# A change to a kernel

A Trainium2 kernel in raw Bass. Each change is traced through the code before it is run; then its result is given, and at the end why.

## The inputs

From the reference program:

~~~python
kernel_name = 'mk_xattn_ffn_d2_seqx_r8_65f710'
~~~

The reference program's inputs, by name, type and shape:

~~~text
x: float32 [64, 128, 128]
ctx_1024: float32 [64, 77, 128]
L0_xattn_Wq: float32 [128, 128]
L0_xattn_bq: float32 [128]
L0_xattn_Wk: float32 [128, 128]
L0_xattn_bk: float32 [128]
L0_xattn_Wv: float32 [128, 128]
L0_xattn_bv: float32 [128]
L0_xattn_Wo: float32 [128, 128]
L0_xattn_bo: float32 [128]
L0_ffn_norm1_w: float32 [128]
L0_ffn_norm2_w: float32 [128]
L0_ffn_Wq: float32 [128, 128]
L0_ffn_Wdkv: float32 [64, 128]
L0_ffn_Wuk: float32 [128, 64]
L0_ffn_Wuv: float32 [128, 64]
L0_ffn_Wo: float32 [128, 128]
L0_ffn_ln_g: float32 [64]
L0_ffn_ln_b: float32 [64]
L0_ffn_gate_w: float32 [4, 128]
L0_ffn_gate_b: float32 [4]
L0_ffn_W1: float32 [4, 512, 128]
L0_ffn_b1: float32 [4, 512]
L0_ffn_W2: float32 [4, 128, 512]
L0_ffn_b2: float32 [4, 128]
L1_xattn_Wq: float32 [128, 512]
L1_xattn_Wk: float32 [128, 512]
L1_xattn_Wv: float32 [128, 512]
L1_xattn_Wo: float32 [512, 128]
L1_xattn_bo: float32 [128]
L1_ffn_router_w: float32 [8, 128]
L1_ffn_expert_w1: float32 [8, 512, 128]
L1_ffn_expert_w2: float32 [8, 128, 512]
~~~

## The kernel

This version passes the check below. Parts that the changes do not touch are left out, as marked.

~~~python
import numpy as np
from contextlib import ExitStack
import concourse.bass as bass
from concourse import mybir
F32 = mybir.dt.float32
F16 = mybir.dt.float16
BF16 = mybir.dt.bfloat16
U16 = mybir.dt.uint16
ALU = mybir.AluOpType
ACT = mybir.ActivationFunctionType
AX = mybir.AxisListType
P = 128
D = 128
NB = 64
KC = 77
GB = 4
NG = NB // GB
TG = GB * P
H = 16
HD = D // H
HQ = 4
WH_ = 8
# ... lines 23 to 26 left out
FC = FF // P
# ... lines 28 to 30 left out
SPLIT_COLS = [
    ("ctx", NB * KC),
    ("a_q", D), ("a_k", D), ("a_v", D), ("a_o", D), ("a_bo", D),
    ("m_q", D), ("m_qs", D), ("m_kv", LAT), ("m_k", D), ("m_ks", D), ("m_v", D), ("m_o", D),
    ("w_q", WHID), ("w_k", WHID), ("w_v", WHID), ("w_o", WHID), ("w_bo", D),
    ("gate", E0), ("gate_b", E0), ("router", E1), ("b2", E0 * D),
# ... lines 37 to 48 left out
def lin(g, mult, add=0):
    i, c = g
    return mult * c + add if i is None else i * (2 * mult) + (mult * c + add)
# ... lines 52 to 55 left out
def wait(engine, semaphore, value):
    if isinstance(value, int) and value <= 0:
        return
    engine.wait_ge(semaphore, value)
# ... lines 60 to 69 left out
class Parts:
    def __init__(self, hi, lo):
        self.hi, self.lo = hi, lo
    def of(self, name, start, width, rows=P):
        a = OFF[name] + start
        return self.hi[:rows, bass.ds(a, width)], self.lo[:rows, bass.ds(a, width)]
def product(pe, out, left, right, first=True, last=True, check=True):
    (lh, ll), (rh, rl) = left, right
    kw = {} if check else {"skip_group_check": True}
    pe.matmul(out, lh, rh, start=first, stop=False, **kw)
    pe.matmul(out, lh, rl, start=False, stop=False, **kw)
    return pe.matmul(out, ll, rh, start=False, stop=last, **kw)
def split_columns(nc, src, n_cols, hi, lo):
    n = n_cols // CH
    with ExitStack() as ctx:
# ... lines 85 to 95 left out
        def _(act):
            for c in range(n):
                act.wait_ge(loaded[c % 2], 16 * (c // 2 + 1))
                act.activation(hi[:, c * CH:(c + 1) * CH], stage[:, c % 2, :], ACT.Copy).then_inc(hi_done, 1)
# ... lines 100 to 112 left out
def narrow_attention(nc, c, X, Y, latent):
    W, SM = c["parts"], c["small"]
# ... lines 115 to 118 left out
    with ExitStack() as ctx:
        def sb(name, shape, dt):
            return ctx.enter_context(nc.sbuf_tensor(f"{tag}_{name}", shape, dt))
# ... lines 122 to 125 left out
        Qd = sb("Qd", [P, 2, HQ, HQ, TG], F16)
        Ks = sb("Ks", [P, 2, HQ, GB * NK], F16)
        qh, ql = sb("qh", [P, TG], F16), sb("ql", [P, TG], F16)
        kh, kl = sb("kh", [P, GB * NK], F16), sb("kl", [P, GB * NK], F16)
# ... lines 130 to 132 left out
        xn = sb("xn", [P, GB, D], F32)
        xh, xl = sb("xh", [P, TG], F16), sb("xl", [P, TG], F16)
        mx = sb("mx", [P, H], F32)
        ng = sb("ng", [P, H], F16)
        mT = sb("mT", [P, 2, P], F16)
# ... lines 138 to 140 left out
        On = sb("On", [P, D], F32)
        oh, ol = sb("oh", [P, P], F16), sb("ol", [P, P], F16)
        if latent:
            sq, ms = sb("sq", [P, D], F32), sb("ms", [P, GB], F32)
# ... lines 145 to 150 left out
            lh, ll = sb("lh", [LAT, TG], F16), sb("ll", [LAT, TG], F16)
        pM = pb("pM", [P, H // 2, P])
        pS = pb("pS", [P, H // 2, P])
        pV = pb("pV", [P, HQ, P])
        pO = pb("pO", [P, 512])
        pP = pb("pP", [P, 512])
        pT = pb("pT", [P, 512])
        pTh = pT[:, 0:P // 2].bitcast(F16)
# ... lines 159 to 169 left out
        oh_done, ol_done, wo_ready, res_done = sem("oh_done"), sem("ol_done"), sem("wo_ready"), sem("res_done")
# ... lines 171 to 186 left out
        def slot(b, half, g, nxt, nxt2):
# ... lines 188 to 190 left out
            return (what, shift(g, 1), 1) if what and nxt else (None, None, 0)
# ... lines 192 to 194 left out
        def walk(engine, begin, step, finish):
            begin()
            groups(engine, lambda g, p, nxt, nxt2: [step(g, p, b, nxt, nxt2) for b in range(GB)])
# ... lines 198 to 204 left out
        def _(pe):
            pe.wait_ge(zeroed, 8)
            def project(what, g, p):
# ... lines 208 to 213 left out
                elif what in ("q", "qs"):
                    wait(pe, evac, use(g, "x") + 1)
                    mm = product(pe, pP[:, :TG], W.of(f"{tag}_{what}", 0, D), (xh[:], xl[:]))
                elif what in ("k", "ks") and not latent:
                    mm = product(pe, pP[:, :GB * KC], W.of("a_k", 0, D), W.of("ctx", lin(g, GB * KC), GB * KC))
                elif what in ("k", "ks"):
                    pe.wait_ge(lat_lo, lin(g, 1, 1))
                    mm = product(pe, pP[:, :TG], W.of(f"m_{what}", 0, D, LAT), (lh[:], ll[:]))
                elif what == "v":
                    for b in range(GB):
                        if latent:
                            s = slice(b * P, (b + 1) * P)
                            mm = product(pe, pP[:, s], (lh[:, s], ll[:, s]), W.of("m_v", 0, D, LAT))
                        else:
                            mm = product(pe, pP[:KC, b * P:(b + 1) * P], W.of("ctx", lin(g, GB * KC, b * KC), KC),
                                         W.of("a_v", 0, D))
                elif what == "lat":
                    wait(pe, evac, use(g, "x") + 1)
                    for b in range(GB):
                        s = slice(b * P, (b + 1) * P)
                        mm = product(pe, pP[:, b * LAT:(b + 1) * LAT], (xh[:, s], xl[:, s]), W.of("m_kv", 0, LAT))
# ... lines 235 to 257 left out
            def scores(g, p, b, half):
                wait(pe, exp_done, lin(g, 2 * GB, 2 * b + half))
                if half == 0:
                    pe.wait_ge(mt_kept, lin(g, GB, b + 1))
                for gg in range(2):
                    hg = 2 * half + gg
                    pe.matmul(pS[:NK, 4 * gg:4 * gg + 4, :], Ks[:, p, hg, b * NK:(b + 1) * NK],
                              Qd[:, p, hg, :, b * P:(b + 1) * P], start=True, stop=False, skip_group_check=True)
                    if latent:
                        pe.matmul(pS[:, 4 * gg:4 * gg + 4, :], c["id16"][:].bitcast(BF16), c["maskS"][:].bitcast(BF16), start=False, stop=False,
                                  skip_group_check=True)
                    for j in range(HQ):
                        mm = pe.matmul(pS[:NK, 4 * gg + j, :], c["sel"][:, HQ * hg + j, :NK], mT[:, b % 2, :],
                                       start=False, stop=(j == HQ - 1), skip_group_check=True)
                mm.then_inc(s_ready, 1)
            def values(g, p, b):
# ... lines 274 to 277 left out
                for hg in range(HQ):
                    for j in range(HQ):
                        h = HQ * hg + j
                        mm = pe.matmul(pV[32 * j:32 * j + HD + 1, hg, :], V[:NK, p, b, h, :], PT[:NK, b % 2, h, :],
                                       start=True, stop=True)
                mm.then_inc(pv_ready, 1)
            def turn_heads(g, b):
                pe.wait_ge(os_kept, lin(g, GB, b + 1))
                wait(pe, res_done, lin(g, GB, b))
# ... lines 287 to 289 left out
            def turn_output(g, b):
                pe.wait_ge(on_done, lin(g, GB, b + 1))
                pe.transpose(pO[:, :P], On[:], c["ident"][:]).then_inc(t2_ready, 1)
            def project_output(g, b):
                pe.wait_ge(oh_done, lin(g, GB, b + 1))
                pe.wait_ge(ol_done, lin(g, GB, b + 1))
                if latent:
                    mm = product(pe, pO[:, :D], (oh[:], ol[:]), W.of("m_o", 0, D))
                else:
                    product(pe, pO[:, :D], (oh[:], ol[:]), W.of("a_o", 0, D), last=False)
                    bh, bl = W.of("a_bo", 0, D)
                    pe.matmul(pO[:, :D], c["row0"][:], bh, start=False, stop=False)
                    mm = pe.matmul(pO[:, :D], c["row0"][:], bl, start=False, stop=True)
                mm.then_inc(wo_ready, 1)
# ... lines 304 to 308 left out
            def step(g, p, b, nxt, nxt2):
                gn, pn, bn = (g, p, b + 1) if b < GB - 1 else (shift(g, 1), 1 - p, 0)
                gp, pp, bp = (g, p, b - 1) if b else (shift(g, -1), 1 - p, GB - 1)
                more = nxt or b < GB - 1
                before = b > 0 or not is_first(g)
                max_transpose(g, p, b)
                what, gw, far = slot(b, 0, g, nxt, nxt2)
# ... lines 316 to 321 left out
                scores(g, p, b, 0)
# ... lines 323 to 326 left out
                what, gw, far = slot(b, 1, g, nxt, nxt2)
                if what:
                    project(what, gw, None)
                if before:
                    turn_output(gp, bp)
                scores(g, p, b, 1)
                if before:
                    project_output(gp, bp)
            def finish():
# ... lines 336 to 338 left out
                turn_output(g, GB - 1)
                project_output(g, GB - 1)
            walk(pe, begin, step, finish)
        @block.scalar
        def _(act):
            def part(what, g):
                u = use(g, what)
                if what == "x":
                    act.wait_ge(used, u + 1)
                    if latent:
                        act.activation(xh[:], pP[:, :TG], ACT.Copy, scale=SM("n1")).then_inc(hi_made, 1)
                    else:
                        act.activation(xh[:], pP[:, :TG], ACT.Copy).then_inc(hi_made, 1)
# ... lines 352 to 356 left out
                elif what in ("qs", "ks"):
# ... lines 358 to 360 left out
                    act.activation(dst[:], t1[:], ACT.Copy).then_inc(hi_made, 1)
                elif what == "latT":
                    act.wait_ge(evac, u + 1)
                    act.activation(lh[:], lt[:], ACT.Copy).then_inc(hi_made, 1)
# ... lines 365 to 377 left out
            def keep_heads(g, b):
                act.wait_ge(pv_ready, lin(g, GB, b + 1))
                wait(act, t1_ready, lin(g, GB, b))
                act.activation(Os[:], pV[:], ACT.Copy).then_inc(os_kept, 1)
            def output_hi(g, b):
                act.wait_ge(t2_ready, lin(g, GB, b + 1))
                wait(act, wo_ready, lin(g, GB, b))
                if latent:
                    act.activation(oh[:], pO[:, :P], ACT.Copy).then_inc(oh_done, 1)
                else:
                    act.activation(oh[:], pO[:, :P], ACT.Identity, bias=SM("bv")).then_inc(oh_done, 1)
# ... lines 389 to 396 left out
            def step(g, p, b, nxt, nxt2):
                gp, pp, bp = (g, p, b - 1) if b else (shift(g, -1), 1 - p, GB - 1)
                before = b > 0 or not is_first(g)
                what, gw, far = slot(b, 0, g, nxt, nxt2)
# ... lines 401 to 407 left out
                what, gw, far = slot(b, 1, g, nxt, nxt2)
                if what:
                    part(what, gw)
                if before:
                    output_hi(gp, bp)
                exps(g, p, b, 1)
            def finish():
                g = (None, NG - 1)
                keep_heads(g, GB - 1)
                output_hi(g, GB - 1)
            walk(act, begin, step, finish)
        @block.vector
        def _(dve):
# ... lines 421 to 519 left out
            def output_lo(g, b):
                dve.wait_ge(oh_done, lin(g, GB, b + 1))
                if latent:
                    dve.tensor_tensor(ol[:], pO[:, :P], oh[:], ALU.subtract).then_inc(ol_done, 1)
                else:
                    dve.scalar_tensor_tensor(ol[:], pO[:, :P], SM("bv"), oh[:], ALU.add,
                                             ALU.subtract).then_inc(ol_done, 1)
            def residual(g, b):
                n = bass.ds(lin(g, GB, b), 1)
                dve.wait_ge(wo_ready, lin(g, GB, b + 1))
                R = Y if latent else X
                dve.tensor_tensor(R[:, n, :], pO[:, :D].rearrange("p (o d) -> p o d", o=1), R[:, n, :],
                                  ALU.add).then_inc(res_done, 1)
            def begin():
# ... lines 534 to 538 left out
                dve.memset(pV[:], 0.0).then_inc(zeroed, 1)
# ... lines 540 to 552 left out
            def step(g, p, b, nxt, nxt2):
                gn, pn, bn = (g, p, b + 1) if b < GB - 1 else (shift(g, 1), 1 - p, 0)
                gp, pp, bp = (g, p, b - 1) if b else (shift(g, -1), 1 - p, GB - 1)
                more = nxt or b < GB - 1
# ... lines 557 to 560 left out
                what, gw, far = slot(b, 0, g, nxt, nxt2)
# ... lines 562 to 574 left out
                what, gw, far = slot(b, 1, g, nxt, nxt2)
                if what:
                    part(what, gw, (p + far) % 2)
                if before:
                    output_lo(gp, bp)
                    residual(gp, bp)
            def finish():
                g = (None, NG - 1)
                divide(g, GB - 1)
                output_lo(g, GB - 1)
                residual(g, GB - 1)
            walk(dve, begin, step, finish)
        @block.gpsimd
        def _(pool):
# ... lines 589 to 603 left out
            def squares(g):
                root(g, lambda: pool.wait_ge(sq_done, lin(g, GB, GB)), own_count(g, "squares"), ms[:], rr[:],
                     1.0 / D, RMS_EPS, rv[:], ms_done)
# ... lines 607 to 624 left out
                    latents(g)
            def begin():
                if not latent:
                    rows((None, 0))
                    rows((None, 1))
                    return
                for what, k in start:
                    if what == "x":
                        rows((None, k))
                        squares((None, k))
                    rope(what, (None, k))
            def step(g, p, b, nxt, nxt2):
                if b == 0 and nxt2:
                    rows(shift(g, 2))
                if not latent:
                    return
                if b == 1 and nxt2:
                    squares(shift(g, 2))
                for half_ in (0, 1):
                    what, gw, far = slot(b, half_, g, nxt, nxt2)
                    if what:
                        rope(what, gw)
            walk(pool, begin, step, lambda: None)
        @block.sync
        def _(sp):
            sp.wait_ge(zeroed, 8)
            def stack(g, p, what):
                if what == "q":
                    sp.wait_ge(rope_lo, lin(g, 2, 1)) if latent else sp.wait_ge(evac, use(g, "q") + 1)
                else:
                    sp.wait_ge(rope_lo, lin(g, 2, 2)) if latent else sp.wait_ge(evac, use(g, "k") + 1)
                settle(sp, c)
                wait(sp, s_ready, lin(g, 2 * GB, -2 * GB))
                settle(sp, c)
                for j in range(HQ):
                    for r in range(3):
                        if what == "q":
                            src = (qh, qh, ql)[r]
                            dst = Qd[32 * j + HD * r:32 * j + HD * (r + 1), p, :, j, :]
                        else:
                            src = (kh, kl, kh)[r]
                            dst = Ks[32 * j + HD * r:32 * j + HD * (r + 1), p, :, :]
                        sp.dma_start(dst, src[32 * j:32 * j + 32, :]).then_inc(q_sent if what == "q" else k_sent, 16)
            def begin():
                stack((None, 0), 0, "q")
                stack((None, 0), 0, "k")
            def step(g, p, b, nxt, nxt2):
                if b == 0 and nxt:
                    stack(shift(g, 1), 1 - p, "q")
                    stack(shift(g, 1), 1 - p, "k")
            walk(sp, begin, step, lambda: None)
    if latent:
        add_rows(nc, X, Y)
def add_rows(nc, X, Y):
    with nc.semaphore("rows_added") as added, nc.Block() as block:
        @block.vector
        def _(dve):
            for n in range(0, NB, 8):
                last = dve.tensor_tensor(X[:, n:n + 8, :], X[:, n:n + 8, :], Y[:, n:n + 8, :], ALU.add)
            last.then_inc(added, 1)
            dve.wait_ge(added, 1)
def wide_attention(nc, c, X):
    W = c["parts"]
    HB = WH_ // 2
    with ExitStack() as ctx:
        def sb(name, shape, dt):
            return ctx.enter_context(nc.sbuf_tensor(f"w_{name}", shape, dt))
        def pb(name, shape, dt=F32):
            return ctx.enter_context(nc.psum_tensor(f"w_{name}", shape, dt))
        def sem(name):
            return ctx.enter_context(nc.semaphore(f"w_{name}"))
        stats, aggr = sb("stats", [P, GB, 6], F32), sb("aggr", [P, GB, 2], F32)
        var, rstd = sb("var", [P, GB], F32), sb("rstd", [P, GB], F32)
        xn = sb("xn", [P, GB, D], F32)
        xh, xl = sb("xh", [P, TG], F16), sb("xl", [P, TG], F16)
        Qh, Ql = sb("Qh", [P, 2, HB, TG], F16), sb("Ql", [P, 2, HB, TG], F16)
        Kh, Kl = sb("Kh", [P, 2, HB, 2, GB * KC], F16), sb("Kl", [P, 2, HB, 2, GB * KC], F16)
        V = sb("V", [P, 2, WH_, WD + 1], F32)
        mx = sb("mx", [P, WH_], F32)
        ng = sb("ng", [P, WH_], F16)
# ... lines 705 to 711 stand in the diff
        heads_out = pV[:, :, :HB * (WD + 1)].rearrange("p b (h d) -> p b h d", d=WD + 1)
        pP = pb("pP", [P, 512])
        pT = pb("pT", [P, 512])
        zeroed, x_norm, ln_st, ln_agg, ln_rstd = (sem("zeroed"), sem("x_norm"), sem("ln_st"), sem("ln_agg"),
                                                  sem("ln_rstd"))
        own, used, hi_made, evac = sem("own"), sem("used"), sem("hi_made"), sem("evac")
        v_kept = sem("v_kept")
        m_ready, m_max, neg, mt_ready, mt_kept = (sem("m_ready"), sem("m_max"), sem("neg"), sem("mt_ready"),
                                                  sem("mt_kept"))
        s_ready, exp_done, pv_ready, rec_done, o_done = (sem("s_ready"), sem("exp_done"), sem("pv_ready"),
                                                         sem("rec_done"), sem("o_done"))
        o_turned = sem("o_turned")
        oh_done, ol_done, wo_ready, res_done = sem("oh_done"), sem("ol_done"), sem("wo_ready"), sem("res_done")
        block = ctx.enter_context(nc.Block())
        LEAD, USES = 2 + 2 * HB, 3 * GB + 1
        def use(g, what, b=0):
            if is_start(g, what):
                return {"x": 0 if g[1] == 0 else LEAD - 1, "q": 1 + 2 * b, "k": 2 + 2 * b}[what]
            if what == "x":
                return lin(g, USES, LEAD - 2 * USES + 3 * GB)
            if what == "v":
                if g[0] is None and g[1] == NG - 1:
                    return LEAD + USES * (NG - 1) - 1 + b
                return lin(g, USES, LEAD + 3 * b + 2)
            return lin(g, USES, LEAD - USES + 3 * b + (what == "k"))
        def is_start(g, what):
            return g[0] is None and (what == "x" and g[1] < 2 or what in "qk" and g[1] == 0)
        def values_before(g, what, b):
            if is_start(g, what):
                return 0
            if what == "x":
                return lin(g, GB, -GB)
            return lin(g, GB, b) if what == "v" else lin(g, GB, b - GB)
        def by_vector(g, what, b=0):
            if is_start(g, what):
                return use(g, what, b) + 1
            if what == "x":
                return lin(g, 2 * GB + 1, LEAD - 2 * (2 * GB + 1) + 2 * GB + 1)
            if what == "v":
                if g[0] is None and g[1] == NG - 1:
                    return LEAD + (2 * GB + 1) * (NG - 1) - 1
                return lin(g, 2 * GB + 1, LEAD + 2 * b + 2)
            return lin(g, 2 * GB + 1, LEAD - (2 * GB + 1) + 2 * b + (what == "k") + 1)
        def earlier(g, b, by):
            if b >= by:
                return g, b - by
            return None if is_first(g) else (shift(g, -1), b - by + GB)
        def walk(engine, begin, step, finish):
            begin()
            groups(engine, lambda g, p, nxt, nxt2: [step(g, p, b, nxt, nxt2) for b in range(GB)])
            finish()
        start = [("x", 0, 0)] + [(w, 0, b) for b in range(HB) for w in "qk"] + [("x", 1, 0)]
        @block.tensor
        def _(pe):
            pe.wait_ge(zeroed, 4)
            def project(what, g, b):
                wait(pe, evac, by_vector(g, what, b) - (what != "v"))
                wait(pe, v_kept, values_before(g, what, b))
                if what == "x":
                    pe.wait_ge(x_norm, lin(g, GB, GB))
                    for t in range(GB):
                        mm = pe.transpose(pP[:, t * P:(t + 1) * P], xn[:, t, :], c["ident"][:])
                elif what == "q":
                    wait(pe, evac, by_vector(g, "x"))
                    mm = product(pe, pP[:, :TG], W.of("w_q", b * P, P), (xh[:], xl[:]))
                elif what == "k":
                    mm = product(pe, pP[:, :GB * KC], W.of("w_k", b * P, P), W.of("ctx", lin(g, GB * KC), GB * KC))
                else:
                    mm = product(pe, pP[:KC, :], W.of("ctx", lin(g, GB * KC, b * KC), KC), W.of("w_v", 0, WHID))
                mm.then_inc(used, 1)
            def maxima(g, p, b):
                wait(pe, m_max, lin(g, GB, b))
                if b == 0:
                    pe.wait_ge(evac, by_vector(g, "k", HB - 1))
                for k in range(HB):
                    mm = pe.matmul(pM[:, 2 * k:2 * k + 2, :KC], Qh[:, p, k, b * P:(b + 1) * P],
                                   Kh[:, p, k, :, b * KC:(b + 1) * KC], start=True, stop=True)
                mm.then_inc(m_ready, 1)
            def max_transpose(g, b):
                pe.wait_ge(neg, lin(g, GB, b + 1))
                wait(pe, res_done, lin(g, GB, b - 2))
                pe.transpose(pT[:, :P // 2].bitcast(F16)[:WH_, :], ng[:], c["ident16"][:]).then_inc(mt_ready, 1)
            def scores(g, p, b):
                wait(pe, exp_done, lin(g, GB, b))
                q, k = slice(b * P, (b + 1) * P), slice(b * KC, (b + 1) * KC)
# ... lines 797 to 802 stand in the diff
                                   start=False, stop=h % HB == HB - 1, skip_group_check=True)
                mm.then_inc(s_ready, 1)
            def values(g, b):
                pe.wait_ge(exp_done, lin(g, GB, b + 1))
                wait(pe, ol_done, lin(g, GB, b))
                pe.wait_ge(v_kept, lin(g, GB, b + 1))
                for h in range(WH_):
                    mm = pe.matmul(heads_out[:, h // HB, h % HB, :], PT[:KC, b % 2, h, :], V[:KC, b % 2, h, :],
                                   start=True, stop=True)
                mm.then_inc(pv_ready, 1)
            def turn_output(g, b):
                pe.wait_ge(o_done, lin(g, GB, b + 1))
                for k in range(HB):
                    mm = pe.transpose(pV[:, 1, k * P:(k + 1) * P], O[:, k * P:(k + 1) * P], c["ident"][:])
                mm.then_inc(o_turned, 1)
            def project_output(g, b, maxima_before):
# ... lines 819 to 826 stand in the diff
            def begin():
                for what, k, b in start:
                    project(what, (None, k), b)
                maxima((None, 0), 0, 0)
                max_transpose((None, 0), 0)
# ... lines 832 to 852 stand in the diff
                if b == GB - 1 and nxt2:
                    project("x", shift(g, 2), 0)
            def finish():
                g = (None, NG - 1)
                project_output(g, GB - 2, NB)
                values(g, GB - 1)
                turn_output(g, GB - 1)
                project_output(g, GB - 1, NB)
            walk(pe, begin, step, finish)
        @block.scalar
        def _(act):
            def part(what, g, p, b):
                act.wait_ge(used, use(g, what, b) + 1)
                if what == "x":
                    act.activation(xh[:], pP[:, :TG], ACT.Copy).then_inc(hi_made, 1)
                elif what == "q":
                    act.activation(Qh[:, p, b, :], pP[:, :TG], ACT.Copy).then_inc(hi_made, 1)
                elif what == "k":
                    act.activation(Kh[:WD, p, b, 0, :], pP[:WD, :GB * KC], ACT.Copy)
                    act.activation(Kh[WD:, p, b, 1, :], pP[WD:, :GB * KC], ACT.Copy).then_inc(hi_made, 1)
                else:
                    wait(act, pv_ready, lin(g, GB, b - 1))
                    act.activation(V[:KC, b % 2, :, :WD], pP[:KC, :].rearrange("k (h d) -> k h d", h=WH_),
                                   ACT.Copy).then_inc(v_kept, 1)
            def exps(g, b):
                act.wait_ge(s_ready, lin(g, GB, b + 1))
                wait(act, pv_ready, lin(g, GB, b - 1))
                act.activation(PT[:KC, b % 2, :, :], pS[:KC], ACT.Exp,
# ... lines 881 to 888 stand in the diff
                    part(what, (None, k), k, b)
            def step(g, p, b, nxt, nxt2):
# ... lines 891 to 900 stand in the diff
            walk(act, begin, step, lambda: output_hi((None, NG - 1), GB - 1))
        @block.vector
        def _(dve):
            def norm_stats(g, start=0, count=GB):
                for b in range(start, start + count):
                    dve.bn_stats(stats[:, b, :], X[:, bass.ds(lin(g, GB, b), 1), :]).then_inc(ln_st, 1)
                for b in range(start, start + count):
                    dve.wait_ge(ln_st, lin(g, GB, b + 1))
                    settle(dve, c)
                    dve.bn_aggr(aggr[:, b, :], stats[:, b, :]).then_inc(ln_agg, 1)
            def norm_rows(g, start=0, count=GB):
                dve.wait_ge(ln_rstd, lin(g, 1, 1))
                if not is_first(g):
                    dve.wait_ge(used, use(shift(g, -1), "x") + 1)
                for b in range(start, start + count):
                    dve.tensor_scalar(xn[:, b:b + 1, :], X[:, bass.ds(lin(g, GB, b), 1), :], aggr[:, b, 0:1],
                                      rstd[:, b:b + 1], ALU.subtract, ALU.mult).then_inc(x_norm, 1)
            def part(what, g, p, b):
                dve.wait_ge(hi_made, by_vector(g, what, b))
                if what == "x":
                    dve.tensor_tensor(xl[:], pP[:, :TG], xh[:], ALU.subtract).then_inc(evac, 1)
                elif what == "q":
                    dve.tensor_tensor(Ql[:, p, b, :], pP[:, :TG], Qh[:, p, b, :], ALU.subtract).then_inc(evac, 1)
                else:
                    for o in range(2):
                        half = slice(WD * o, WD * (o + 1))
                        tt = dve.tensor_tensor(Kl[half, p, b, o, :], pP[half, :GB * KC], Kh[half, p, b, o, :],
                                               ALU.subtract)
                    tt.then_inc(evac, 1)
            def take_max(g, b):
                dve.wait_ge(m_ready, lin(g, GB, b + 1))
                wait(dve, neg, lin(g, GB, b))
                dve.tensor_reduce(out=mx[:], in_=pM[:, :, :KC], op=ALU.max,
                                  axis=AX.X).then_inc(m_max, 1)
                dve.wait_ge(m_max, lin(g, GB, b + 1))
                wait(dve, mt_ready, lin(g, GB, b))
                dve.tensor_scalar(ng[:], mx[:], -1.0 / SHIFT, None, ALU.mult).then_inc(neg, 1)
            def keep_max(g, b):
                dve.wait_ge(mt_ready, lin(g, GB, b + 1))
                wait(dve, s_ready, lin(g, GB, b - 1))
                dve.tensor_copy(mT[:WH_, b % 2, :], pT[:, :P // 2].bitcast(F16)[:WH_, :]).then_inc(mt_kept, 1)
            def divide(g, b):
                dve.wait_ge(pv_ready, lin(g, GB, b + 1))
                dve.reciprocal(rec[:], heads_out[:, :, :, WD:]).then_inc(rec_done, 1)
                dve.wait_ge(rec_done, lin(g, GB, b + 1))
                wait(dve, o_turned, lin(g, GB, b))
                dve.tensor_tensor(O[:].rearrange("p (b h d) -> p b h d", b=2, h=HB), heads_out[:, :, :, :WD],
# ... lines 948 to 954 stand in the diff
                dve.wait_ge(wo_ready, lin(g, GB, b + 1))
                dve.tensor_tensor(X[:, n, :], pT[:, :D].rearrange("p (o d) -> p o d", o=1), X[:, n, :],
                                  ALU.add).then_inc(res_done, 1)
            def begin():
                dve.memset(mT[:].bitcast(F32), 0.0).then_inc(zeroed, 1)
                dve.memset(V[:], 1.0).then_inc(zeroed, 1)
                dve.memset(Kh[:].bitcast(F32), 0.0).then_inc(zeroed, 1)
                dve.memset(Kl[:].bitcast(F32), 0.0).then_inc(zeroed, 1)
                dve.wait_ge(zeroed, 4)
                for what, k, b in start:
                    if what == "x":
                        norm_stats((None, k))
                        norm_rows((None, k))
                    part(what, (None, k), k, b)
                take_max((None, 0), 0)
                keep_max((None, 0), 0)
            def step(g, p, b, nxt, nxt2):
                gn, bn = (g, b + 1) if b < GB - 1 else (shift(g, 1), 0)
# ... lines 973 to 994 stand in the diff
                g = (None, NG - 1)
                residual(g, GB - 2)
                divide(g, GB - 1)
                output_lo(g, GB - 1)
                residual(g, GB - 1)
            walk(dve, begin, step, finish)
        @block.gpsimd
        def _(pool):
            def rows(g):
                pool.wait_ge(ln_agg, lin(g, GB, GB))
                wait(pool, x_norm, lin(g, GB, 0))
                settle(pool, c)
                pool.tensor_scalar(var[:], aggr[:, :, 1], 1.0, LN_EPS, ALU.mult, ALU.add).then_inc(own, 1)
                pool.wait_ge(own, lin(g, 1, 1))
                pool.tensor_tensor(rstd[:], var[:], c["mhalf"][:, 0:GB], ALU.pow).then_inc(ln_rstd, 1)
            rows((None, 0))
            rows((None, 1))
            groups(pool, lambda g, p, nxt, nxt2: rows(shift(g, 2)) if nxt2 else None)
def route(nc, c, S, XH, XL, WR, second):
    W, SM = c["parts"], c["small"]
    E = E1 if second else E0
    tag = "e1" if second else "e0"
    gate = "router" if second else "gate"
    with ExitStack() as ctx:
        def sb(name, shape, dt):
            return ctx.enter_context(nc.sbuf_tensor(f"{tag}r_{name}", shape, dt))
        def sem(name):
            return ctx.enter_context(nc.semaphore(f"{tag}r_{name}"))
        stats, aggr = sb("stats", [P, 2, GB, 6], F32), sb("aggr", [P, 2, GB, 2], F32)
        ms, var, rstd = sb("ms", [P, 2, GB], F32), sb("var", [P, 2, GB], F32), sb("rstd", [P, 2, GB], F32)
        sq = sb("sq", [P, D], F32)
        xn = sb("xn", [P, 2, GB, D], F32)
        LG = sb("LG", [P, NB, E], F32)
        a_, b_, c_ = (sb(k, [P, NB, E], F32) for k in "abc")
        v1, v2, d1, d2 = (sb(k, [P, NB], F32) for k in ("v1", "v2", "d1", "d2"))
        pX = ctx.enter_context(nc.psum_tensor(f"{tag}r_pX", [P, 2, TG], F32))
        pL = ctx.enter_context(nc.psum_tensor(f"{tag}r_pL", [P, 2, 512], F32))
        st, agg, root, rstd_done, rows = sem("st"), sem("agg"), sem("root"), sem("rstd_done"), sem("rows")
        turned, hi_made, lo_made, scored, kept = sem("turned"), sem("hi_made"), sem("lo_made"), sem("scored"), sem("kept")
        picked, asked, exp_done = sem("picked"), sem("asked"), sem("exp_done")
        block = ctx.enter_context(nc.Block())
        def every(engine, step):
            groups(engine, lambda g, p, nxt, nxt2: step(g, p))
        def ahead(engine, early, late):
            early((None, 0), 0)
            groups(engine, lambda g, p, nxt, nxt2: (early(shift(g, 1), 1 - p) if nxt else None, late(g, p)))
        @block.tensor
        def _(pe):
            def turn(g, p):
                pe.wait_ge(rows, lin(g, 1, 1))
                wait(pe, lo_made, lin(g, 1, -1))
                for t in range(GB):
                    mm = pe.transpose(pX[:, p, t * P:(t + 1) * P], xn[:, p, t, :], c["ident"][:])
                mm.then_inc(turned, 1)
            def score(g, p):
                pe.wait_ge(lo_made, lin(g, 1, 1))
                wait(pe, kept, lin(g, 1, -1))
                for t in range(GB):
                    rows_ = bass.ds(lin(g, TG, t * P), P)
                    out = pL[:, p, t * E:(t + 1) * E]
                    mm = product(pe, out, (XH[:, rows_], XL[:, rows_]), W.of(gate, 0, E), last=second)
                    if not second:
                        gh, gl = W.of("gate_b", 0, E)
                        pe.matmul(out, c["row0"][:], gh, start=False, stop=False)
                        mm = pe.matmul(out, c["row0"][:], gl, start=False, stop=True)
                mm.then_inc(scored, 1)
            ahead(pe, turn, score)
        @block.scalar
        def _(act):
            def squares(g, p):
                wait(act, rstd_done, lin(g, 1, -1))
                for t in range(GB):
                    wait(act, agg, lin(g, GB, t))
                    act.activation(sq[:], S[:, bass.ds(lin(g, GB, t), 1), :], ACT.Square,
                                   accum_out=ms[:, p, t:t + 1]).then_inc(agg, 1)
            def hi(g, p):
                act.wait_ge(turned, lin(g, 1, 1))
                out = XH[:, bass.ds(lin(g, TG), TG)]
                if second:
                    act.activation(out, pX[:, p, :], ACT.Copy).then_inc(hi_made, 1)
                else:
                    act.activation(out, pX[:, p, :], ACT.Copy, scale=SM("n2")).then_inc(hi_made, 1)
# ... lines 1077 to 1083 left out
        def _(pool):
            def roots(g, p):
# ... lines 1086 to 1089 left out
                pool.tensor_scalar(var[:, p, :], src, 1.0 if second else 1.0 / D, LN_EPS if second else RMS_EPS,
# ... lines 1091 to 1095 left out
        def _(dve):
# ... lines 1097 to 1129 left out
            def step(g, p, nxt, nxt2):
                if second and nxt2:
                    statistics(shift(g, 2), p)
                if nxt:
# ... lines 1134 to 1142 left out
            def over(v):
                return v[:].rearrange("p (n o) -> p n o", o=1).to_broadcast([P, NB, E])
            def first_max(values, value, onehot, work):
                then(dve.tensor_reduce(out=value[:], in_=values[:], op=ALU.max, axis=AX.X))
                then(dve.tensor_tensor(work[:], values[:], over(value), ALU.is_equal))
                then(dve.tensor_tensor(work[:], work[:], c["first"][:, :, :E].to_broadcast([P, NB, E]), ALU.mult))
# ... lines 1149 to 1166 left out
def experts(nc, c, X, XH, XL, WR, second, parts):
    W, SM = c["parts"], c["small"]
# ... lines 1169 to 1171 left out
    with ExitStack() as ctx:
        def sem(name):
            return ctx.enter_context(nc.semaphore(f"{tag}x_{name}"))
        gh = ctx.enter_context(nc.sbuf_tensor(f"{tag}_gh", [P, NU, TG], F16))
        gl = ctx.enter_context(nc.sbuf_tensor(f"{tag}_gl", [P, NU, TG], F16))
        g32 = ctx.enter_context(nc.sbuf_tensor(f"{tag}_g32", [P, NA, TG], F32))
        pU = ctx.enter_context(nc.psum_tensor(f"{tag}_pU", [P, NU, TG], F32))
        pY = ctx.enter_context(nc.psum_tensor(f"{tag}_pY", [P, 2, GB, D], F32))
# ... lines 1180 to 1182 left out
        def _(pe):
            with pe.Fori(0, NG, 1) as g:
                def raise_(u):
# ... lines 1186 to 1188 left out
                    product(pe, pU[:, u % NU, :], parts(0, e * FF + f * P, P), (XH[:, toks], XL[:, toks])).then_inc(up, 1)
                def lower(u):
# ... lines 1191 to 1194 left out
                    for t in range(GB):
                        out = pY[:, e % 2, t, :]
                        ts = slice(t * P, (t + 1) * P)
                        mm = product(pe, out, (gh[:, u % NU, ts], gl[:, u % NU, ts]), parts(1, e * FF + f * D, D),
                                     first=f == 0 and t == 0, last=f == FC - 1 and (second or False), check=False)
                        if f == FC - 1 and not second:
                            bh, bl = W.of("b2", e * D, D)
# ... lines 1202 to 1225 left out
        def _(dve):
            with dve.Fori(0, NG, 1) as g:
                def add(e):
                    dve.wait_ge(down, g * U + (e + 1) * FC)
                    for t in range(GB):
                        n = bass.ds(g * GB + t, 1)
                        last = dve.scalar_tensor_tensor(X[:, n, :], pY[:, e % 2, t:t + 1, :], WR[:, n, e], X[:, n, :],
                                                        ALU.mult, ALU.add)
                    last.then_inc(summed, 1)
# ... lines 1235 to 1240 left out
def build(nc, ins, out, stop=99):
    ctx = ExitStack()
    with ctx:
        def sb(name, shape, dt):
            return ctx.enter_context(nc.sbuf_tensor(name, shape, dt))
        X = sb("X", [P, NB, D], F32)
        YW = sb("YW", [P, NB * D], F32)
        Y = YW[:].rearrange("p (n d) -> p n d", n=NB)
        SH, SL = sb("SH", [P, NSPLIT], F16), sb("SL", [P, NSPLIT], F16)
        small = sb("small", [P, NSMALL], F32)
        c = {
# ... lines 1252 to 1254 left out
            "ident": sb("ident", [P, P], F32), "ident16": sb("ident16", [P, P], F16), "id16": sb("identb", [P, P], U16),
            "maskM": sb("maskM", [P, HQ, P], U16), "maskS": sb("maskS", [P, HQ, P], U16),
            "sel": sb("sel", [P, H, P], F16), "row0": sb("row0", [P, P], F16),
            "cos": sb("cos", [P, P], F32), "sin": sb("sin", [P, P], F32), "mhalf": sb("mhalf", [P, 8], F32), "first": sb("first", [P, 1, E1], F32),
        }
        load_all(nc, [(X[:], ins["x"].rearrange("n t d -> t n d")), (small[:], ins["small"])]
                 + [(c[k][:], ins[k]) for k in ("ident", "ident16", "id16", "maskM", "maskS", "sel", "row0", "cos",
                                               "sin", "mhalf", "first")], "first")
# ... lines 1263 to 1266 left out
        def moe(second, S, parts):
            with (nc.sbuf_tensor(f"XH{second}", [P, NB * P], F16) as XH, nc.sbuf_tensor(f"XL{second}", [P, NB * P], F16) as XL,
                  nc.sbuf_tensor(f"WR{second}", [P, NB, E1 if second else E0], F32) as WR):
                route(nc, c, S, XH, XL, WR, second)
                experts(nc, c, X, XH, XL, WR, second, parts)
        if stop > 2:
            moe(False, Y, lambda k, a, n: c["parts"].of(("w1a", "w2a")[k], a, n))
        if stop > 3:
            wide_attention(nc, c, X)
        if stop > 4:
            late = YW[:].bitcast(F16)
# ... lines 1278 to 1285 left out
def shape_constants():
# ... lines 1287 to 1301 left out
    return {"ident": np.eye(P, dtype=f), "ident16": np.eye(P, dtype=np.float16), "id16": b16(np.eye(P)),
            "maskM": tile4(maskM), "maskS": tile4(maskM.T), "sel": sel, "row0": row0,
            "cos": cos.astype(f), "sin": sin.astype(f), "mhalf": np.full((P, 8), -0.5, f),
            "first": np.ascontiguousarray(np.broadcast_to(f(E1) - np.arange(E1, dtype=f), (P, 1, E1)))}
def lay_out(a):
    f = np.float32
    r = np.arange(D)
# ... lines 1309 to 1313 left out
    up = lambda w: w.transpose(2, 0, 1).reshape(D, -1)
    down = lambda w: w.reshape(w.shape[0], D, FC, P).transpose(3, 0, 2, 1).reshape(P, -1)
    cols = {
        "ctx": a["ctx_1024"].transpose(2, 0, 1).reshape(D, -1),
# ... lines 1318 to 1323 left out
        "w_o": a["L1_xattn_Wo"].reshape(FC, P, D).transpose(1, 0, 2).reshape(P, -1), "w_bo": row(a["L1_xattn_bo"]),
# ... lines 1325 to 1349 left out
~~~

## The check

Each version is built for the chip and then run in the instruction-level simulator with its race detector on. The run must end, and the outputs must be finite and agree with the reference within bounds. A version can fail by a data race, a semaphore race, a deadlock, NaN or inf, wrong values, a read of memory that it has not written, or a refusal by the build. The simulator fills memory that was never written with NaN and refuses most reads of bytes that still belong to an earlier tile.

## Change 1, to the kernel above

~~~diff
--- before.py
+++ after.py
@@ -705,7 +705,7 @@
         mT = sb("mT", [P, 2, P], F16)
         PT = sb("PT", [P, 2, WH_, P], F32)
         rec, O = sb("rec", [P, 2, HB, 1], F32), sb("O", [P, WHID], F32)
-        oh, ol = sb("oh", [P, HB, P], F16), sb("ol", [P, HB, P], F16)
+        oh, ol = sb("oh", [P, 2, HB, P], F16), sb("ol", [P, 2, HB, P], F16)
         pM = pb("pM", [P, WH_, P])
         pS = pb("pS", [P, WH_, P])
         pV = pb("pV", [P, 2, 512])
@@ -797,6 +797,7 @@
                 for h in range(WH_):
                     product(pe, pS[:KC, h, :], (Kh[:, p, h // 2, h % 2, k], Kl[:, p, h // 2, h % 2, k]),
                             (Qh[:, p, h // 2, q], Ql[:, p, h // 2, q]), first=h % HB == 0, last=False, check=False)
+            def shift_scores(g, b):
                 pe.wait_ge(mt_kept, lin(g, GB, b + 1))
                 for h in range(WH_):
                     mm = pe.matmul(pS[:KC, h, :], c["sel"][:, h, :KC], mT[:, b % 2, :],
@@ -819,8 +820,9 @@
                 pe.wait_ge(oh_done, lin(g, GB, b + 1))
                 pe.wait_ge(ol_done, lin(g, GB, b + 1))
                 pe.wait_ge(mt_kept, maxima_before)
+                wait(pe, res_done, lin(g, GB, b))
                 for k in range(HB):
-                    product(pe, pT[:, :D], (oh[:, k, :], ol[:, k, :]), W.of("w_o", k * D, D), first=k == 0, last=False)
+                    product(pe, pT[:, :D], (oh[:, b % 2, k, :], ol[:, b % 2, k, :]), W.of("w_o", k * D, D), first=k == 0, last=False)
                 bh, bl = W.of("w_bo", 0, D)
                 pe.matmul(pT[:, :D], c["row0"][:], bh, start=False, stop=False)
                 pe.matmul(pT[:, :D], c["row0"][:], bl, start=False, stop=True).then_inc(wo_ready, 1)
@@ -832,21 +834,22 @@
             def step(g, p, b, nxt, nxt2):
                 gn, pn, bn = (g, p, b + 1) if b < GB - 1 else (shift(g, 1), 1 - p, 0)
                 one, two = earlier(g, b, 1), earlier(g, b, 2)
-                if two:
-                    project_output(*two, lin(g, GB, b + 1))
                 if one:
                     values(*one)
                 if nxt:
                     project("q", shift(g, 1), b)
                 if b < GB - 1:
                     maxima(gn, pn, bn)
+                scores(g, p, b)
+                if one:
+                    turn_output(*one)
                 if nxt:
                     project("k", shift(g, 1), b)
-                scores(g, p, b)
+                shift_scores(g, b)
+                if two:
+                    project_output(*two, lin(g, GB, b + 1))
                 if nxt and b == GB - 1:
                     maxima(gn, pn, bn)
-                if one:
-                    turn_output(*one)
                 project("v", g, b)
                 if nxt or b < GB - 1:
                     max_transpose(gn, bn)
@@ -881,8 +884,8 @@
                                scale=float(WD) ** -0.5).then_inc(exp_done, 1)
             def output_hi(g, b):
                 act.wait_ge(o_turned, lin(g, GB, b + 1))
-                wait(act, wo_ready, lin(g, GB, b))
-                act.activation(oh[:].rearrange("p k t -> p (k t)"), pV[:, 1, :], ACT.Copy).then_inc(oh_done, 1)
+                wait(act, wo_ready, lin(g, GB, b - 1))
+                act.activation(oh[:, b % 2].rearrange("p k t -> p (k t)"), pV[:, 1, :], ACT.Copy).then_inc(oh_done, 1)
             def begin():
                 act.wait_ge(zeroed, 4)
                 for what, k, b in start:
@@ -891,10 +894,11 @@
                 one = earlier(g, b, 1)
                 if nxt:
                     part("q", shift(g, 1), 1 - p, b)
+                if one:
+                    output_hi(*one)
+                if nxt:
                     part("k", shift(g, 1), 1 - p, b)
                 exps(g, b)
-                if one:
-                    output_hi(*one)
                 part("v", g, p, b)
                 if b == GB - 1 and nxt2:
                     part("x", shift(g, 2), p, 0)
@@ -948,7 +952,7 @@
                                   rec[:].to_broadcast([P, 2, HB, WD]), ALU.mult).then_inc(o_done, 1)
             def output_lo(g, b):
                 dve.wait_ge(oh_done, lin(g, GB, b + 1))
-                dve.tensor_tensor(ol[:].rearrange("p k t -> p (k t)"), pV[:, 1, :], oh[:].rearrange("p k t -> p (k t)"),
+                dve.tensor_tensor(ol[:, b % 2].rearrange("p k t -> p (k t)"), pV[:, 1, :], oh[:, b % 2].rearrange("p k t -> p (k t)"),
                                   ALU.subtract).then_inc(ol_done, 1)
             def residual(g, b):
                 n = bass.ds(lin(g, GB, b), 1)
@@ -973,22 +977,22 @@
                 one, two = earlier(g, b, 1), earlier(g, b, 2)
                 if nxt2:
                     (norm_stats if b < 2 else norm_rows)(shift(g, 2), 2 * (b % 2), 2)
-                if two:
-                    residual(*two)
                 if one:
                     divide(*one)
                 if nxt:
                     part("q", shift(g, 1), 1 - p, b)
                 if b < GB - 1:
                     take_max(gn, bn)
+                if one:
+                    output_lo(*one)
                 if nxt:
                     part("k", shift(g, 1), 1 - p, b)
+                if two:
+                    residual(*two)
                 if nxt and b == GB - 1:
                     take_max(gn, bn)
                 if nxt or b < GB - 1:
                     keep_max(gn, bn)
-                if one:
-                    output_lo(*one)
                 if b == GB - 1 and nxt2:
                     part("x", shift(g, 2), p, 0)
             def finish():
~~~

### Trace

1. Hunks in order.
 - `oh`, `ol` become `[P, 2, HB, P]` F16 (SBUF, two slots).
 - `scores` is split. The `mt_kept` wait, the `sel`/`mT` matmuls and the `s_ready` increment move to `shift_scores`; bank pair `pS`.
 - `project_output` gains `wait(pe, res_done, lin(g, GB, b))` and reads slot `b % 2`; bank `pT`.
 - PE `step` is reordered: `values`, q, `maxima`, `scores`, `turn_output`, k, `shift_scores`, `project_output`, late `maxima`, v, `max_transpose`.
 - `output_hi` waits on `wo_ready` one count lower and writes slot `b % 2`.
 - ACT `step`: `output_hi` moves between q and k.
 - `output_lo` uses slots.
 - DVE `step`: `output_lo` moves before part k, `residual` after it.

Below, n is the running block index, 4g+b, from 0 to 63.

2. Shapes and space. `oh[:, b % 2]` is `[P, 4, 128]`, flattened to `[P, 512]`, matching `pV[:, 1, :]`. `oh[:, b % 2, k, :]` is `[P, 128]`, as before. PE still takes F16 SBUF operands and writes PSUM. Growth is 1024 bytes per partition for each of the two buffers, 2 KiB in all; the SBUF total needs `NSPLIT`, which is left out. PSUM is unchanged: `pM` 2, `pS` 2, `pV` 2, `pP` 1 and `pT` 1 make eight banks.

3. Slot reuse of `oh`. At step n, ACT runs `output_hi(n-1)`, writing slot (n-1)%2, last used by n-3. Its wait `lin(g, GB, b - 1)` is n-2, so products 0..n-3 are complete. For n-1 = 0 the value is -1 and is skipped; for 1 it is 0; for 2 it is 1, which covers block 0, the same slot. For 63 it is 62, covering block 61. GB is 4, so `b % 2` keeps alternating across groups. The lower count is exactly enough.

4. Slot reuse of `ol`. Does DVE overwrite a slot that PE still reads? `output_lo(n-1)` waits `oh_done` ≥ n, and that increment follows ACT's wait on `wo_ready` ≥ n-2. `wo_ready` sits on the last matmul of block n-3's projection, and the Trainium skill's TensorE page says matmuls complete in program order. The chain covers it.

5. `pT` is shared by `max_transpose` and `project_output`. At step n, `project_output(n-2)` waits `mt_kept` ≥ n+1, so the transpose of block n has been copied out. The new wait makes `res_done` ≥ n-2, so `residual(n-3)` has read the earlier product. Then `max_transpose(n+1)` waits `res_done` ≥ n-1, covering `residual(n-2)`. At n=0 and 1 there is no projection; `shift_scores(n)` has waited `mt_kept` ≥ n+1 before transpose n+1, so the previous copy is out. At n=2 the transpose of 3 waits `res_done` ≥ 1. No overlap remains on this bank.

6. The score groups stay open between `scores` and `shift_scores`. Does anything clear their bits? The instructions between are `turn_output`, into `pV[:, 1, ...]`, and project k, into `pP`. The Trainium skill's PSUM page gives a zero region as one bank times the written quadrants, so `pS` banks are untouched. Starts at h=0 and h=4 fall one in each `pS` bank (4 × 512 bytes = 2 KiB). The shift matmuls therefore still add, and `skip_group_check=True` is on both halves.

7. `s_ready` now fires from `shift_scores`, on its last matmul, after all products. `exps(n)` waits n+1, so it reads full sums. `scores(n+1)` waits `exp_done` ≥ n+1 before overwriting `pS`. `mT[:, b % 2]` is read only after `mt_kept` ≥ n+1; `keep_max(n+1)` waits `s_ready` ≥ n before taking slot (n+1)%2, whose last reader is `shift_scores(n-1)`. Moving the wait past `scores` exposes no `mT` read.

8. `pV`. `values(n-1)` at step n waits `ol_done` ≥ n-1, so `output_lo(n-2)` has left bank 1, and its predecessors left both banks. `turn_output(n-1)` waits `o_done` ≥ n, raised after both DVE reads in `divide`. ACT reads bank 1 after `o_turned`, DVE after `oh_done`. Each handover has a semaphore, so no two engines meet in the bank.

9. `pP` order. PE issues q, k, v, and x at b=3. ACT consumes q, k, v, x; DVE q, k, x. `use` and `by_vector` index the same sequence. Project k waits for DVE's q evacuation. Project v waits for k's. The next q waits `v_kept` ≥ n+1 for step n+1. Moving other work between them changes no count.

10. `Qh`/`Kh` halves. Part q at (g,0) overwrites half 1-p, whose last readers are the scores of block 3 in g-1. Project q's `used` increment comes after those on PE, in program order. `maxima(gn, 0)` still waits for the fourth k evacuation before its reads, and the next group's `scores` follow it on PE.

11. Deadlock, a middle step n.
 - PE `values(n-1)` needs `exp_done` n and `ol_done` n-1, both from step n-1.
 - DVE `divide(n-1)` then runs.
 - q passes PE, ACT, DVE.
 - `maxima(n+1)` needs `m_max` n+1, from step n-1, and DVE `take_max` consumes it.
 - `scores(n)` and `turn_output(n-1)` need earlier results.
 - ACT `output_hi` needs `wo_ready` n-2, from step n-1; DVE `output_lo` follows.
 - k passes in the same order on all three.
 - `shift_scores` needs `keep_max(n)` of step n-1; `exps(n)` follows.
 - `project_output(n-2)` needs `ol_done` n-1, from step n-1; DVE `residual(n-2)` follows.
 
 No engine waits on work behind its own queue position.

12. Group edge, b=3. PE issues `project_output` before the late `maxima`; DVE issues `residual` before the late `take_max`. Same relative order. `max_transpose` then needs `neg` and `res_done` n-1, both available. Project x follows v, with `x_norm` from `norm_rows` at the start of DVE steps 2 and 3.

13. The finish. `project_output(62)` waits `res_done` ≥ 62; `residual(61)` ran in step 63. `values(63)` needs `ol_done` ≥ 63, from step 63. DVE does `residual(62)`, then `divide(63)`; `turn_output(63)` follows. ACT `output_hi(63)` needs `wo_ready` ≥ 62. `project_output(63)` waits `res_done` ≥ 63, met by `residual(62)`, then `residual(63)` ends. In the last group q and k vanish on all engines together, since each tests `nxt`.

14. Names. `shift_scores(g, b)` uses only `g`, `b`, `mT`, `c` and its own `mm`; `scores` no longer returns or increments. `one` and `two` are computed before every moved call. The body of `groups` is left out, but the new waits use the same `lin` forms, and their values turn positive before any loop group that is not first.

15. Weighing: no fault found. The riskiest new access is the two-slot write of `oh` with the relaxed wait, closed by `wait(act, wo_ready, lin(g, GB, b - 1))`; next is `pT`, closed by the added `res_done` wait. The forecast is that the version passes.

Verdict before the run: it passes the check (chance of passing: 90 in 100).

### Result

The version passed the check.

## Why change 1 passed

A near version failed with a data race:

~~~text
PsumBankConflict: PSUM bank conflict (core 0): PE WRITE(w_pT) and the earlier DVE READ(w_pT) both use PSUM bank 7, partitions 0-31, and nothing orders them: the earlier instruction is DVE instruction #3433 and engine PE is only synchronized with DVE instructions through #3432.
Prior Instruction I-13645 : DVE TensorTensor wait:S[w_wo_ready]>=62 out=[dt.float32@X_set+7808:[[8192, 128], [1, 128]]] in=[dt.float32@w_pT_set:[[512, 128], [1, 128]], dt.float32@X_set+7808:[[8192, 128], [1, 128]]] op=AluOpType.add  update:S[w_res_done]++1
[cut]
~~~

From that version to this one:

~~~diff
--- before.py
+++ after.py
@@ -821,4 +821,5 @@
                 pe.wait_ge(ol_done, lin(g, GB, b + 1))
                 pe.wait_ge(mt_kept, maxima_before)
+                wait(pe, res_done, lin(g, GB, b))
                 for k in range(HB):
                     product(pe, pT[:, :D], (oh[:, b % 2, k, :], ol[:, b % 2, k, :]), W.of("w_o", k * D, D), first=k == 0, last=False)
@@ -860,5 +861,4 @@
                 values(g, GB - 1)
                 turn_output(g, GB - 1)
-                pe.wait_ge(res_done, NB - 1)
                 project_output(g, GB - 1, NB)
             walk(pe, begin, step, finish)
~~~

The weakest place is `pT`, which `max_transpose` and `project_output` write and `residual` reads. Inside the loop another wait also covers it: before step n's projection, `max_transpose(n)` has waited on `wait(pe, res_done, lin(g, GB, b - 2))`, so n-2 residuals are done and `residual(n-3)` has read the bank.

Step 63 issues no further `max_transpose`, so the projection of block 62 in `finish` lacks that cover. The old order covered it: `residual(*two)` stood before `output_lo(*one)`, so the `ol_done` count of 63 implied `residual(61)`. The change swaps the two on DVE.

The line that now holds is `wait(pe, res_done, lin(g, GB, b))`. For block 62 it asks for 62, which `residual(61)` supplies.

The near version lacked that line and had `pe.wait_ge(res_done, NB - 1)` only before the last projection. Its message names the unordered DVE read: the add waiting on `w_wo_ready` >= 62, which is `residual(61)`, instruction #3433. PE was synchronized through #3432, likely `output_lo(62)`, the instruction just before it in step 63. The PE write is likely the projection of block 62.

The rule comes from the message and the PSUM page: two engines on one bank and quadrant must be ordered.

On a chip. No chip run of this version is shown, and a pass in the simulator leaves that open.

The trace in hindsight. The forecast was right. Step 13 decided it: "`project_output(62)` waits `res_done` ≥ 62; `residual(61)` ran in step 63" is exactly the pair the near version left unordered. Step 5 covers the same bank inside the loop, and its counts recount correctly.

No step's conclusion proved false here, though step 14's list of names is short: `shift_scores` also uses `pS`, `KC` and `s_ready`, all in scope. Step 15 put the `oh` slots first and `pT` second; the near run shows `pT` failing once its wait is missing, while removal of the `oh` wait is not run.

Step 14 rested on the left-out body of `groups`, and step 2 on the unseen `NSPLIT`. The pass settles both for the build and simulator, and with them the deadlock walk of steps 11 to 13.

To carry over. When a reader of a shared PSUM bank is moved behind the instruction whose semaphore used to imply it, check every next writer for a wait on the reader itself. Check the epilogue separately, where waits supplied by the loop's other instructions no longer occur.
